# Synchronisation and layout rework of the two-layer GNN kernel: search scratch, node-product PSUM banks, Pool gather waits, padding edges

A Trainium2 kernel in raw Bass, reviewed for correctness before it was run.

## The reference

~~~python
import numpy as np
import jax
import jax.numpy as jnp
def _softmax(x, axis=-1):
    return jax.nn.softmax(x, axis=axis)
def _gelu(x):
    return jax.nn.gelu(x, approximate=True)
def _silu(x):
    return jax.nn.silu(x)
def _sigmoid(x):
    return jax.nn.sigmoid(x)
def _layernorm(x, axis=-1, eps=1e-05):
    m = jnp.mean(x, axis=axis, keepdims=True)
    v = jnp.var(x, axis=axis, keepdims=True)
    return (x - m) / jnp.sqrt(v + eps)
def _scatter_add(tgt, idx, src, axis=0):
    return tgt.at[idx].add(src)
def _segment_sum(src, seg, n):
    return jax.ops.segment_sum(src, seg, n)
kernel_name = 'mk_gnn_preln_d1_gnn_r8_1869bc'
def setup_inputs(seed: int=0):
    np.random.seed(seed)
    _w = jnp.asarray
    def _rec_inputs():
        import jax
        import jax.numpy as jnp
        _gk = jax.random.key(seed)
        x = -0.0001006 + 1 * jax.random.normal(jax.random.fold_in(_gk, 1), (6250, 96), jnp.float32)
        src = jax.random.randint(jax.random.fold_in(_gk, 2), (200000,), 0, 6250, jnp.int32)
        dst = jnp.minimum((6250 * jax.random.uniform(jax.random.fold_in(_gk, 3), (200000,)) ** 2.0).astype(jnp.int32), 49999)
        _o = jnp.argsort(dst, stable=True)
        src = src[_o]
        dst = dst[_o]
        edge_attr_32 = 0.000196303 + 1.00016 * jax.random.normal(jax.random.fold_in(_gk, 11), (200000, 32), jnp.float32)
        return (x, src, dst, edge_attr_32)
    x, src, dst, edge_attr_32 = _rec_inputs()
    def _L0_gnn_setup():
        import jax, jax.numpy as jnp
        import numpy as np
        N, E = (6250, 100000)
        DIN = DOUT = 96
        DE = 32
        def _egnn_conv(x, src, dst, edge_attr, W_msg, W_edge, W_root, b):
            msg = x[src] @ W_msg + edge_attr @ W_edge
            agg = jax.ops.segment_max(msg, dst, num_segments=x.shape[0])
            agg = jnp.where(jnp.isneginf(agg), 0.0, agg)
            return agg + x @ W_root + b
        key = jax.random.key(seed)
        ks = jax.random.split(key, 10)
        rn = lambda k, sh, sc: jax.random.normal(k, sh, jnp.float32) * sc
        return {'X': rn(ks[0], (N, DIN), 1.0), 'edge_index': jax.random.randint(ks[1], (2, E), 0, N, jnp.int32), 'edge_attr': rn(ks[2], (E, DE), 1.0), 'W1_msg': rn(ks[3], (DIN, DOUT), DIN ** (-0.5)), 'W1_edge': rn(ks[4], (DE, DOUT), DE ** (-0.5)), 'W1_root': rn(ks[5], (DIN, DOUT), DIN ** (-0.5)), 'b1': jnp.zeros((DOUT,), jnp.float32), 'W2_msg': rn(ks[6], (DOUT, DOUT), DOUT ** (-0.5)), 'W2_edge': rn(ks[7], (DE, DOUT), DE ** (-0.5)), 'W2_root': rn(ks[8], (DOUT, DOUT), DOUT ** (-0.5)), 'b2': jnp.zeros((DOUT,), jnp.float32)}
    _L0_gnn_all = _L0_gnn_setup()
    _L0_gnn_in = {k: v for k, v in _L0_gnn_all.items() if k in ('W1_msg', 'W1_edge', 'W1_root', 'b1', 'W2_msg', 'W2_edge', 'W2_root', 'b2')}
    del _L0_gnn_all
    return {'x': x, 'src': src, 'dst': dst, 'edge_attr_32': edge_attr_32, 'L0_gnn_W1_msg': _L0_gnn_in['W1_msg'], 'L0_gnn_W1_edge': _L0_gnn_in['W1_edge'], 'L0_gnn_W1_root': _L0_gnn_in['W1_root'], 'L0_gnn_b1': _L0_gnn_in['b1'], 'L0_gnn_W2_msg': _L0_gnn_in['W2_msg'], 'L0_gnn_W2_edge': _L0_gnn_in['W2_edge'], 'L0_gnn_W2_root': _L0_gnn_in['W2_root'], 'L0_gnn_b2': _L0_gnn_in['b2']}
def reference(x, src, dst, edge_attr_32, L0_gnn_W1_msg, L0_gnn_W1_edge, L0_gnn_W1_root, L0_gnn_b1, L0_gnn_W2_msg, L0_gnn_W2_edge, L0_gnn_W2_root, L0_gnn_b2):
    import jax
    import jax.numpy as jnp
    def _L0_gnn_ref(X, edge_index, edge_attr, W1_msg, W1_edge, W1_root, b1, W2_msg, W2_edge, W2_root, b2):
        import jax, jax.numpy as jnp
        import numpy as np
        N, E = (6250, 100000)
        DIN = DOUT = 96
        DE = 32
        def _egnn_conv(x, src, dst, edge_attr, W_msg, W_edge, W_root, b):
            msg = x[src] @ W_msg + edge_attr @ W_edge
            agg = jax.ops.segment_max(msg, dst, num_segments=x.shape[0])
            agg = jnp.where(jnp.isneginf(agg), 0.0, agg)
            return agg + x @ W_root + b
        src, dst = (edge_index[0], edge_index[1])
        c1 = jax.nn.leaky_relu(_egnn_conv(X, src, dst, edge_attr, W1_msg, W1_edge, W1_root, b1))
        c2 = jax.nn.leaky_relu(_egnn_conv(c1, src, dst, edge_attr, W2_msg, W2_edge, W2_root, b2))
        return c2
    edge_index = jnp.stack([src, dst])
    h = jnp.maximum(_layernorm(x, axis=-1), 0.0)
    x = x + _L0_gnn_ref(h, edge_index, edge_attr_32, L0_gnn_W1_msg, L0_gnn_W1_edge, L0_gnn_W1_root, L0_gnn_b1, L0_gnn_W2_msg, L0_gnn_W2_edge, L0_gnn_W2_root, L0_gnn_b2)
    return x
_drawn_inputs = setup_inputs
def setup_inputs(seed=0):
    import zlib
    import numpy as np
    out = dict(_drawn_inputs(seed))
    spreads = {'L0_gnn_b1': (0.0, 0.295), 'L0_gnn_b2': (0.0, 0.429)}
    factors = {}
    for name, (base, spread) in spreads.items():
        noise = np.random.default_rng([zlib.crc32(name.encode()), seed]).standard_normal(out[name].shape)
        drawn = base * np.exp(spread * noise) if base else spread * noise
        out[name] = jnp.asarray(drawn.astype(out[name].dtype))
    for name, factor in factors.items():
        out[name] = (out[name] * factor).astype(out[name].dtype)
    return out
~~~

## The kernel before

This version failed with a data race:

~~~text
RaceCondition: Single-core race (core 0)
WRITE(junk_act) without proper synchronization with prior op WRITE(junk_act) which is Activation instruction #1, but this WRITE is only synchronized with Activation instructions through #0.
Prior Instruction I-1160 : ACT Activation wait:S[mids_ready]>=1 out=[dt.float32@junk_act_set:[[448, 128], [1, 448]], dt.float32@signs_set:[[51, 128], [1, 1]]] in=[dt.int32@row_last_sb_set:[[448, 128], [1, 448]], dt.float32@node_mid_set:[[51, 128], [1, 1]], -1, 0] func=ActivationFunctionType.Sign  update:S[signs_ready]++1
Current Instruction I-1161 : ACT Activation out=[dt.float32@junk_act_set:[[448, 128], [1, 448]], dt.float32@signs_set+1:[[51, 128], [1, 1]]] in=[dt.int32@row_last_sb_set:[[448, 128], [1, 448]], dt.float32@node_mid_set+1:[[51, 128], [1, 1]], -1, 0] func=ActivationFunctionType.Sign  update:S[signs_ready]++1
~~~

~~~python
import concourse.bass as bass
from concourse import mybir
from contextlib import ExitStack
P = 128
N_NODES, N_EDGES, D, DE = 6250, 200000, 96, 32
NODE_CHUNK = 5
NODE_CHUNKS = 10
NODE_TILES = NODE_CHUNK * NODE_CHUNKS
NODE_ROWS = P * NODE_TILES
GROUP = 4
CHUNK_GROUPS = 7
CHUNK = GROUP * CHUNK_GROUPS
CHUNKS = 56
STEPS = CHUNK * CHUNKS
EDGE_ROWS = P * STEPS
ROUNDS = CHUNKS // 2
GROUPS = STEPS // GROUP
SEARCH = 448
SEARCH_COLS = NODE_TILES + 1
SEARCH_BATCH = 17
META = 2 * CHUNK + 1
assert SEARCH * SEARCH == EDGE_ROWS and SEARCH_COLS % SEARCH_BATCH == 0
BIG = 3.4e38
EPS = 1e-5
SLOPE = 0.01
def build(nc, x, meta, ea_t, dst_runs, prev_last, dst_rows, row_last, w_nodes, w_edges, biases, out):
    fp32, i32 = mybir.dt.float32, mybir.dt.int32
    ALU, ACT, AX = mybir.AluOpType, mybir.ActivationFunctionType, mybir.AxisListType
    y_table = nc.dram_tensor("y_table", (NODE_ROWS, D), fp32, kind="Internal").ap()
    maxima = nc.dram_tensor("maxima", (EDGE_ROWS + 1, D), fp32, kind="Internal").ap()
    maxima_runs = maxima[0:EDGE_ROWS, :].rearrange("(p t) d -> p (t d)", p=P)
    y_runs = y_table.rearrange("(p k) d -> p (k d)", p=P)
    with ExitStack() as ctx:
        def sb(name, shape, dt=fp32):
            return ctx.enter_context(nc.sbuf_tensor(name, shape, dt))
        def sem(name):
            return ctx.enter_context(nc.semaphore(name))
        x_sb = sb("x_sb", [P, NODE_TILES * D])
        root_sb = sb("root_sb", [P, NODE_TILES * D])
        ring = sb("ring", [P, 2 * CHUNK * D])
        squares = ring[:, 0:NODE_TILES * D]
        ea = sb("ea", [P, 2, CHUNK_GROUPS * P])
        meta_sb = sb("meta_sb", [P, 2, META], i32)
        same = sb("same", [P, 2, CHUNK])
        cut = sb("cut", [P, 2, CHUNK])
        dst_sb = sb("dst_sb", [P, STEPS], i32)
        prev_sb = sb("prev_sb", [P, 1], i32)
        rows_sb = sb("rows_sb", [P, SEARCH_COLS, SEARCH], i32)
        row_last_sb = sb("row_last_sb", [P, SEARCH], i32)
        junk_act = sb("junk_act", [P, SEARCH])
        junk_dve = sb("junk_dve", [P, STEPS])
        node_id_i = sb("node_id_i", [P, SEARCH_COLS], i32)
        node_id = sb("node_id", [P, SEARCH_COLS])
        node_mid = sb("node_mid", [P, SEARCH_COLS])
        signs = sb("signs", [P, SEARCH_COLS])
        row_f = sb("row_f", [P, SEARCH_COLS])
        row_i = sb("row_i", [P, SEARCH_COLS], i32)
        in_row = sb("in_row", [P, SEARCH_COLS])
        ends = sb("ends", [P, SEARCH_COLS])
        has_edges = sb("has_edges", [P, NODE_TILES])
        agg_row_f = sb("agg_row_f", [P, NODE_TILES])
        agg_row = sb("agg_row", [P, NODE_TILES], i32)
        agg_idx = sb("agg_idx", [P, 2, NODE_CHUNK], i32)
        agg = sb("agg", [P, 2, NODE_CHUNK * D])
        h = sb("h", [P, 2, NODE_CHUNK * D])
        hT = sb("hT", [D, 2, NODE_CHUNK * P])
        y_sb = sb("y_sb", [P, 2, NODE_CHUNK * D])
        pre = sb("pre", [P, 2, NODE_CHUNK * D])
        res = sb("res", [P, 2, NODE_CHUNK * D])
        stats = sb("stats", [P, 4, NODE_TILES])
        ident = sb("ident", [P, P])
        w_node_sb = sb("w_node_sb", [D, 2, 2 * D])
        w_edge_sb = sb("w_edge_sb", [P, 2, GROUP * D])
        bias_sb = sb("bias_sb", [P, 2, D])
        zero_row = sb("zero_row", [1, D])
        zero_state = sb("zero_state", [P, D])
        run_base_i = sb("run_base_i", [P, 1], i32)
        run_base = sb("run_base", [P, 1])
        dst_first = sb("dst_first", [P, 1])
        first_len = sb("first_len", [P, 1])
        goes_on = sb("goes_on", [P, 1])
        carry_cut = sb("carry_cut", [P, 1])
        one_segment = sb("one_segment", [P, 1])
        through = sb("through", [P, 1])
        through_cut = sb("through_cut", [P, D])
        through_cutT = sb("through_cutT", [D, P])
        patch_row_f = sb("patch_row_f", [P, 1])
        patch_row = sb("patch_row", [P, 1], i32)
        carryT = sb("carryT", [D, P + 1])
        patch_in = sb("patch_in", [P, D])
        patched = sb("patched", [P, D])
        psum = ctx.enter_context(nc.psum_tensor("psum", [P, 8 * 512], fp32))
        def edge_bank(g):
            return psum[:, 512 * g:512 * g + GROUP * D]
        hT_ps = psum[0:D, 0:NODE_CHUNK * P]
        def node_ps(half):
            return psum[:, 1024 + 1536 * half:2560 + 1536 * half].rearrange("p (k c) -> p k c", c=256)
        lastT_ps = psum[0:D, 3584:3584 + P]
        carry_ps = psum[:, 3584 + P:3584 + P + D]
        x_in = sem("x_in")
        ident_zeroed = sem("ident_zeroed")
        ident_ready = sem("ident_ready")
        blocks_zeroed = sem("blocks_zeroed")
        w_in = sem("w_in")
        zero_ready = sem("zero_ready")
        zero_stored = sem("zero_stored")
        search_in = sem("search_in")
        dst_in = sem("dst_in")
        pool_chain = sem("pool_chain")
        mids_ready = sem("mids_ready")
        signs_ready = sem("signs_ready")
        rows_found = sem("rows_found")
        rows_in = [sem(f"rows_in{b}") for b in range(SEARCH_COLS // SEARCH_BATCH)]
        dve_chain = sem("dve_chain")
        centred = sem("centred")
        squared = sem("squared")
        var_ready = sem("var_ready")
        std_ready = sem("std_ready")
        agg_rows_ready = sem("agg_rows_ready")
        through_ready = sem("through_ready")
        throughT_ready = sem("throughT_ready")
        throughT_copied = sem("throughT_copied")
        patch_row_ready = sem("patch_row_ready")
        h_ready = sem("h_ready")
        hT_ready = sem("hT_ready")
        hT_copied = sem("hT_copied")
        node_ready = sem("node_ready")
        y_copied = sem("y_copied")
        y_stored = [sem("y_stored0"), sem("y_stored1")]
        root_stored = sem("root_stored")
        meta_in = [sem("meta_in0"), sem("meta_in1")]
        ea_in = [sem("ea_in0"), sem("ea_in1")]
        gathered = [sem(f"gathered{s}") for s in range(2 * CHUNK_GROUPS)]
        edge_ready = sem("edge_ready")
        same_ready = sem("same_ready")
        cut_ready = sem("cut_ready")
        msg_ready = sem("msg_ready")
        steps_done = sem("steps_done")
        maxima_stored = [sem("maxima_stored0"), sem("maxima_stored1")]
        lastT_ready = sem("lastT_ready")
        carryT_ready = sem("carryT_ready")
        carry_ready = sem("carry_ready")
        patch_in_ready = sem("patch_in_ready")
        patched_ready = sem("patched_ready")
        patch_stored = sem("patch_stored")
        idx_ready = sem("idx_ready")
        agg_in = [sem("agg_in0"), sem("agg_in1")]
        pre_ready = sem("pre_ready")
        act_ready = sem("act_ready")
        res_ready = sem("res_ready")
        out_stored = [sem("out_stored0"), sem("out_stored1")]
        block = ctx.enter_context(nc.Block())
        def rounds(eng, layer, body):
            if layer == 0:
                body(0, 0)
                with eng.Fori(1, ROUNDS) as i:
                    body(i, i)
            else:
                with eng.Fori(0, ROUNDS) as i:
                    body(i, i + ROUNDS)
        def node_rounds(eng, stage, body):
            n = NODE_CHUNKS // 2
            if stage == 0:
                body(0, 0)
                with eng.Fori(1, n) as i:
                    body(i, i)
            else:
                with eng.Fori(0, n) as i:
                    body(i, i + n * stage)
        def past(n):
            return not (isinstance(n, int) and n < 1)
        def ring_chunk(half):
            return ring[:, half * CHUNK * D:(half + 1) * CHUNK * D]
        def ring_group(slot):
            return ring[:, slot * GROUP * D:(slot + 1) * GROUP * D]
        def ring_step(slot, j):
            at = (slot * GROUP + j) * D
            return ring[:, at:at + D]
        @block.sync
        def _(sp):
            sp.dma_start(row_last_sb[:, :], row_last.to_broadcast((P, SEARCH))).then_inc(search_in, 16)
            sp.dma_start(x_sb[:, :], x.rearrange("(p k) d -> p (k d)", p=P)).then_inc(x_in, 16)
            for layer in range(2):
                sp.dma_start(w_node_sb[:, layer, :], w_nodes[layer]).then_inc(w_in, 16)
                sp.dma_start(bias_sb[:, layer, :], biases[layer].to_broadcast((P, D))).then_inc(w_in, 16)
            sp.wait_ge(blocks_zeroed, 1)
            for layer in range(2):
                for j in range(GROUP):
                    sp.dma_start(w_edge_sb[j * DE:(j + 1) * DE, layer, j * D:(j + 1) * D],
                                 w_edges[layer]).then_inc(w_in, 16)
            sp.dma_start(dst_sb[:, :], dst_runs).then_inc(dst_in, 16)
            sp.dma_start(prev_sb[:, :], prev_last).then_inc(dst_in, 16)
            sp.wait_ge(zero_ready, 1)
            sp.dma_start(maxima[EDGE_ROWS:EDGE_ROWS + 1, :], zero_row[:, :]).then_inc(zero_stored, 16)
            def load_round(i, m):
                for half in range(2):
                    if past(m):
                        sp.wait_ge(steps_done, GROUP * CHUNK_GROUPS * (2 * m + half - 1))
                    sp.dma_start(meta_sb[:, half, :], meta[bass.ds(2 * i + half, 1), :, :]
                                 .rearrange("a p c -> (a p) c")).then_inc(meta_in[half], 16)
                    if past(m):
                        sp.wait_ge(edge_ready, CHUNK_GROUPS * (2 * m + half - 1))
                    sp.dma_start(ea[:, half, :], ea_t[bass.ds(2 * i + half, 1), :, :]
                                 .rearrange("a p c -> (a p) c")).then_inc(ea_in[half], 16)
            rounds(sp, 0, load_round)
            rounds(sp, 1, load_round)
            out_runs = out.rearrange("(p k) d -> p (k d)", p=P)
            def store_round(i, m):
                for half in range(2):
                    sp.wait_ge(res_ready, 2 * i + half + 1)
                    sp.dma_start(out_runs[:, bass.ds((2 * i + half) * (NODE_CHUNK * D), NODE_CHUNK * D)],
                                 res[:, half, :]).then_inc(out_stored[half], 16)
            node_rounds(sp, 2, store_round)
            for half in range(2):
                sp.wait_ge(out_stored[half], 16 * (NODE_CHUNKS // 2))
        @block.gpsimd
        def _(pool):
            links = [0]
            def link(ins):
                links[0] += 1
                ins.then_inc(pool_chain, 1)
                pool.wait_ge(pool_chain, links[0])
            link(pool.iota(node_id_i[:, :], pattern=[[1, SEARCH_COLS]], base=-1, channel_multiplier=NODE_TILES))
            link(pool.tensor_copy(node_id[:, :], node_id_i[:, :]))
            pool.tensor_scalar(node_mid[:, :], node_id[:, :], 0.5, None, ALU.add).then_inc(mids_ready, 1)
            link(pool.iota(run_base_i[:, :], pattern=[[0, 1]], base=0, channel_multiplier=STEPS))
            pool.tensor_copy(run_base[:, :], run_base_i[:, :]).then_inc(mids_ready, 1)
            pool.memset(w_edge_sb[:, :, :], 0.0).then_inc(blocks_zeroed, 1)
            pool.memset(zero_row[:, :], 0.0).then_inc(zero_ready, 1)
            pool.memset(ident[:, :], 0.0).then_inc(ident_zeroed, 1)
            pool.wait_ge(ident_zeroed, 1)
            pool.affine_select(out=ident[:, :], in_=ident[:, :], compare_op=ALU.not_equal, fill=1.0,
                               base=0, pattern=[[-1, P]], channel_multiplier=1).then_inc(ident_ready, 1)
            for b in range(SEARCH_COLS // SEARCH_BATCH):
                cols = slice(b * SEARCH_BATCH, (b + 1) * SEARCH_BATCH)
                pool.wait_ge(signs_ready, (b + 1) * SEARCH_BATCH)
                pool.tensor_scalar(row_f[:, cols], signs[:, cols], 0.5, SEARCH / 2,
                                   ALU.mult, ALU.add).then_inc(rows_found, 1)
                pool.wait_ge(rows_found, 2 * b + 1)
                pool.tensor_copy(row_i[:, cols], row_f[:, cols]).then_inc(rows_found, 1)
                pool.wait_ge(rows_found, 2 * b + 2)
                for k in range(b * SEARCH_BATCH, (b + 1) * SEARCH_BATCH):
                    pool.indirect_dma_start(
                        out=rows_sb[:, k, :], out_offset=None, in_=dst_rows[:, :],
                        in_offset=bass.IndirectOffsetOnAxis(ap=row_i[:, k:k + 1], axis=0),
                    ).then_inc(rows_in[b], 16)
            def gather_edges(layer):
                for half in range(2):
                    pool.wait_ge(y_stored[half], 16 * (NODE_CHUNKS // 2) * (layer + 1))
                def gather_round(i, m):
                    for half in range(2):
                        pool.wait_ge(meta_in[half], 16 * (m + 1))
                        if past(m):
                            pool.wait_ge(maxima_stored[half], 16 * m)
                            pool.wait_ge(steps_done, GROUP * (CHUNK_GROUPS * (2 * m + half - 1) + 1))
                        for g in range(CHUNK_GROUPS):
                            slot = half * CHUNK_GROUPS + g
                            for j in range(GROUP):
                                t = g * GROUP + j
                                pool.indirect_dma_start(
                                    out=ring_step(slot, j), out_offset=None, in_=y_table[:, :],
                                    in_offset=bass.IndirectOffsetOnAxis(ap=meta_sb[:, half, t:t + 1], axis=0),
                                ).then_inc(gathered[slot], 16)
                rounds(pool, layer, gather_round)
            def patch_runs(layer):
                for half in range(2):
                    pool.wait_ge(maxima_stored[half], 16 * ROUNDS * (layer + 1))
                pool.wait_ge(patch_row_ready, 1)
                if layer:
                    pool.wait_ge(patch_stored, 16 * layer)
                pool.indirect_dma_start(
                    out=patch_in[:, :], out_offset=None, in_=maxima[:, :],
                    in_offset=bass.IndirectOffsetOnAxis(ap=patch_row[:, 0:1], axis=0),
                ).then_inc(patch_in_ready, 16)
                pool.wait_ge(patched_ready, layer + 1)
                pool.indirect_dma_start(
                    out=maxima[:, :], out_offset=bass.IndirectOffsetOnAxis(ap=patch_row[:, 0:1], axis=0),
                    in_=patched[:, :], in_offset=None,
                ).then_inc(patch_stored, 16)
                pool.wait_ge(patch_stored, 16 * (layer + 1))
            def gather_aggregates(layer):
                pool.wait_ge(agg_rows_ready, 1)
                pool.wait_ge(zero_stored, 16)
                def agg_round(i, m):
                    n = m - NODE_CHUNKS // 2
                    for half in range(2):
                        wait_free(n, half)
                        pool.tensor_copy(agg_idx[:, half, :],
                                         agg_row[:, bass.ds((2 * i + half) * NODE_CHUNK, NODE_CHUNK)]
                                         ).then_inc(idx_ready, 1)
                        pool.wait_ge(idx_ready, 2 * n + half + 1)
                        for k in range(NODE_CHUNK):
                            pool.indirect_dma_start(
                                out=agg[:, half, k * D:(k + 1) * D], out_offset=None, in_=maxima[:, :],
                                in_offset=bass.IndirectOffsetOnAxis(ap=agg_idx[:, half, k:k + 1], axis=0),
                            ).then_inc(agg_in[half], 16)
                def wait_free(n, half):
                    if past(n):
                        pool.wait_ge(pre_ready, 2 * n + half - 1)
                r = NODE_CHUNKS // 2
                if layer == 0:
                    agg_round(0, r)
                    with pool.Fori(1, r) as i:
                        agg_round(i, i + r)
                else:
                    with pool.Fori(0, r) as i:
                        agg_round(i, i + 2 * r)
            for layer in range(2):
                gather_edges(layer)
                patch_runs(layer)
                gather_aggregates(layer)
        @block.scalar
        def _(act):
            act.wait_ge(search_in, 16)
            act.wait_ge(mids_ready, 1)
            for k in range(SEARCH_COLS):
                nc.scalar.activation(junk_act[:, :], row_last_sb[:, :], ACT.Sign, scale=-1.0,
                                     bias=node_mid[:, k:k + 1], accum_out=signs[:, k:k + 1]).then_inc(signs_ready, 1)
                if k == SEARCH_BATCH:
                    act.wait_ge(centred, 1)
                    nc.scalar.activation(squares, root_sb[:, :], ACT.Square).then_inc(squared, 1)
            act.wait_ge(var_ready, 1)
            nc.scalar.activation(stats[:, 2, :], stats[:, 1, :], ACT.Sqrt).then_inc(std_ready, 1)
            act.wait_ge(throughT_ready, 1)
            nc.scalar.copy(through_cutT[:, :], lastT_ps).then_inc(throughT_copied, 1)
            def node_copies(stage):
                def copy_round(i, m):
                    for half in range(2):
                        n = 2 * m + half
                        act.wait_ge(hT_ready, n + 1)
                        if past(m):
                            act.wait_ge(node_ready, n - 1)
                        nc.scalar.copy(hT[:, half, :], hT_ps).then_inc(hT_copied, 1)
                        act.wait_ge(node_ready, n + 1)
                        if past(m):
                            act.wait_ge(y_stored[half], 16 * m)
                        nc.scalar.copy(y_sb[:, half, :].rearrange("p (k c) -> p k c", c=D),
                                       node_ps(half)[:, 0:NODE_CHUNK, 0:D]).then_inc(y_copied, 1)
                        act.wait_ge(y_copied, n + 1)
                        act.dma_start(y_runs[:, bass.ds((2 * i + half) * (NODE_CHUNK * D), NODE_CHUNK * D)],
                                      y_sb[:, half, :]).then_inc(y_stored[half], 16)
                node_rounds(act, stage, copy_round)
            def store_maxima(layer):
                def store_round(i, m):
                    for half in range(2):
                        act.wait_ge(steps_done, CHUNK * (2 * m + half + 1))
                        act.dma_start(maxima_runs[:, bass.ds((2 * i + half) * (CHUNK * D), CHUNK * D)],
                                      ring_chunk(half)).then_inc(maxima_stored[half], 16)
                rounds(act, layer, store_round)
            for layer in range(2):
                node_copies(layer)
                store_maxima(layer)
            for half in range(2):
                act.wait_ge(maxima_stored[half], 16 * ROUNDS * 2)
        @block.vector
        def _(dve):
            links = [0]
            def link(ins):
                links[0] += 1
                ins.then_inc(dve_chain, 1)
                dve.wait_ge(dve_chain, links[0])
            def tiles(ap):
                return ap.rearrange("p (k c) -> p k c", c=D)
            def per_tile(ap, n=NODE_TILES):
                return ap.unsqueeze(2).to_broadcast((P, n, D))
            mean, var, std, rstd = (stats[:, s, :] for s in range(4))
            dve.wait_ge(x_in, 16)
            link(nc.vector.tensor_reduce(mean, tiles(x_sb[:, :]), axis=AX.X, op=ALU.add))
            link(nc.vector.tensor_scalar(mean, mean, 1.0 / D, None, ALU.mult))
            nc.vector.tensor_tensor(tiles(root_sb[:, :]), tiles(x_sb[:, :]), per_tile(mean),
                                    ALU.subtract).then_inc(centred, 1)
            dve.wait_ge(squared, 1)
            link(nc.vector.tensor_reduce(var, tiles(squares), axis=AX.X, op=ALU.add))
            nc.vector.tensor_scalar(var, var, 1.0 / D, EPS, ALU.mult, ALU.add).then_inc(var_ready, 1)
            dve.wait_ge(std_ready, 1)
            link(nc.vector.reciprocal(rstd, std))
            dve.wait_ge(dst_in, 32)
            dve.wait_ge(mids_ready, 2)
            link(nc.vector.tensor_copy(dst_first[:, :], dst_sb[:, 0:1]))
            link(nc.vector.tensor_scalar(junk_dve[:, :], dst_sb[:, :], dst_first[:, 0:1], 0.0, ALU.is_equal,
                                         ALU.add, accum_out=first_len[:, :]))
            link(nc.vector.tensor_tensor(goes_on[:, :], prev_sb[:, :], dst_first[:, :], ALU.is_equal))
            link(nc.vector.tensor_scalar(carry_cut[:, :], goes_on[:, :], -1.0, BIG, ALU.add, ALU.mult))
            link(nc.vector.tensor_scalar(one_segment[:, :], first_len[:, :], float(STEPS), None, ALU.is_equal))
            link(nc.vector.tensor_tensor(through[:, :], goes_on[:, :], one_segment[:, :], ALU.mult))
            link(nc.vector.tensor_scalar(through[:, :], through[:, :], -1.0, BIG, ALU.add, ALU.mult))
            nc.vector.tensor_copy(through_cut[:, :], through[:, 0:1].to_broadcast((P, D))).then_inc(through_ready, 1)
            link(nc.vector.scalar_tensor_tensor(patch_row_f[:, :], first_len[:, :], -1.0, run_base[:, :],
                                                ALU.add, ALU.add))
            nc.vector.tensor_copy(patch_row[:, :], patch_row_f[:, :]).then_inc(patch_row_ready, 1)
            link(nc.vector.memset(carryT[:, 0:1], 0.0))
            link(nc.vector.memset(zero_state[:, :], 0.0))
            def root_terms(stage, i, m):
                for half in range(2):
                    dve.wait_ge(node_ready, 2 * m + half + 1)
                    nc.vector.tensor_tensor(
                        tiles(root_sb[:, bass.ds((2 * i + half) * (NODE_CHUNK * D), NODE_CHUNK * D)]),
                        node_ps(half)[:, 0:NODE_CHUNK, D:2 * D],
                        bias_sb[:, stage, :].unsqueeze(1).to_broadcast((P, NODE_CHUNK, D)),
                        ALU.add).then_inc(root_stored, 1)
            def norm_round(i, m):
                for half in range(2):
                    if past(m):
                        dve.wait_ge(hT_ready, 2 * m + half - 1)
                    nc.vector.scalar_tensor_tensor(
                        tiles(h[:, half, :]),
                        tiles(root_sb[:, bass.ds((2 * i + half) * (NODE_CHUNK * D), NODE_CHUNK * D)]), 0.0,
                        per_tile(stats[:, 3, bass.ds((2 * i + half) * NODE_CHUNK, NODE_CHUNK)], NODE_CHUNK),
                        ALU.max, ALU.mult).then_inc(h_ready, 1)
                root_terms(0, i, m)
            def find_ends():
                for k in range(SEARCH_COLS):
                    if k % SEARCH_BATCH == 0:
                        dve.wait_ge(rows_in[k // SEARCH_BATCH], 16 * SEARCH_BATCH)
                    ins = nc.vector.tensor_scalar(junk_dve[:, 0:SEARCH], rows_sb[:, k, :], node_id[:, k:k + 1],
                                                  0.0, ALU.is_le, ALU.add, accum_out=in_row[:, k:k + 1])
                    link(ins)
                link(nc.vector.scalar_tensor_tensor(ends[:, :], row_f[:, :], float(SEARCH), in_row[:, :],
                                                    ALU.mult, ALU.add))
                link(nc.vector.tensor_tensor(has_edges[:, :], ends[:, 1:], ends[:, 0:NODE_TILES], ALU.is_gt))
                link(nc.vector.scalar_tensor_tensor(agg_row_f[:, :], ends[:, 1:], -1.0 - EDGE_ROWS,
                                                    has_edges[:, :], ALU.add, ALU.mult))
                link(nc.vector.tensor_scalar(agg_row_f[:, :], agg_row_f[:, :], float(EDGE_ROWS), None, ALU.add))
                nc.vector.tensor_copy(agg_row[:, :], agg_row_f[:, :]).then_inc(agg_rows_ready, 1)
            def reduce_edges(layer):
                def edge_round(i, m):
                    for half in range(2):
                        dve.wait_ge(meta_in[half], 16 * (m + 1))
                        nc.vector.tensor_tensor(same[:, half, :], meta_sb[:, half, CHUNK:2 * CHUNK],
                                                meta_sb[:, half, CHUNK + 1:META], ALU.is_equal).then_inc(same_ready, 1)
                        dve.wait_ge(same_ready, 2 * m + half + 1)
                        nc.vector.tensor_scalar(cut[:, half, :], same[:, half, :], -1.0, BIG,
                                                ALU.add, ALU.mult).then_inc(cut_ready, 1)
                        dve.wait_ge(cut_ready, 2 * m + half + 1)
                        for g in range(CHUNK_GROUPS):
                            slot = half * CHUNK_GROUPS + g
                            n = CHUNK_GROUPS * (2 * m + half) + g
                            dve.wait_ge(gathered[slot], 16 * GROUP * (m + 1))
                            dve.wait_ge(edge_ready, n + 1)
                            nc.vector.tensor_tensor(ring_group(slot), ring_group(slot), edge_bank(g),
                                                    ALU.add).then_inc(msg_ready, 1)
                            dve.wait_ge(msg_ready, n + 1)
                            for j in range(GROUP):
                                before = slot * GROUP + j - 1
                                prev = ring_step(0, before % (2 * CHUNK))
                                if past(GROUP * n + j):
                                    dve.wait_ge(steps_done, GROUP * n + j)
                                else:
                                    prev = zero_state[:, :]
                                nc.vector.scalar_tensor_tensor(
                                    ring_step(slot, j), prev, cut[:, half, g * GROUP + j:g * GROUP + j + 1],
                                    ring_step(slot, j), ALU.add, ALU.max).then_inc(steps_done, 1)
                rounds(dve, layer, edge_round)
            def carry_runs(layer):
                dve.wait_ge(lastT_ready, layer + 1)
                dve.wait_ge(throughT_copied, 1)
                nc.vector.tensor_tensor_scan(carryT[:, 1:P + 1], through_cutT[:, :], lastT_ps, 0.0,
                                             ALU.add, ALU.max).then_inc(carryT_ready, 1)
                dve.wait_ge(carry_ready, layer + 1)
                dve.wait_ge(patch_in_ready, 16 * (layer + 1))
                nc.vector.scalar_tensor_tensor(patched[:, :], carry_ps, carry_cut[:, 0:1], patch_in[:, :],
                                               ALU.add, ALU.max).then_inc(patched_ready, 1)
            def update(stage):
                def update_round(i, m):
                    n = m - NODE_CHUNKS // 2
                    for half in range(2):
                        cols = bass.ds((2 * i + half) * (NODE_CHUNK * D), NODE_CHUNK * D)
                        c = 2 * n + half
                        dve.wait_ge(agg_in[half], 16 * NODE_CHUNK * (n + 1))
                        nc.vector.tensor_tensor(pre[:, half, :], agg[:, half, :], root_sb[:, cols],
                                                ALU.add).then_inc(pre_ready, 1)
                        dve.wait_ge(pre_ready, c + 1)
                        if stage == 1:
                            dve.wait_ge(hT_ready, 2 * m + half - 1)
                        nc.vector.scalar_tensor_tensor(
                            h[:, half, :], pre[:, half, :], SLOPE, pre[:, half, :],
                            ALU.mult, ALU.max).then_inc(h_ready if stage == 1 else act_ready, 1)
                        if stage == 2:
                            dve.wait_ge(act_ready, 2 * i + half + 1)
                            free_res(i, half)
                            nc.vector.tensor_tensor(res[:, half, :], h[:, half, :], x_sb[:, cols],
                                                    ALU.add).then_inc(res_ready, 1)
                    if stage == 1:
                        root_terms(1, i, m)
                def free_res(i, half):
                    if past(i):
                        dve.wait_ge(out_stored[half], 16 * i)
                r = NODE_CHUNKS // 2
                if stage == 2:
                    update_round(0, 2 * r)
                    with dve.Fori(1, r) as i:
                        update_round(i, i + 2 * r)
                else:
                    node_rounds(dve, stage, update_round)
            node_rounds(dve, 0, norm_round)
            find_ends()
            reduce_edges(0)
            carry_runs(0)
            update(1)
            reduce_edges(1)
            carry_runs(1)
            update(2)
        @block.tensor
        def _(pe):
            pe.wait_ge(ident_ready, 1)
            pe.wait_ge(w_in, 16 * (4 + 2 * GROUP))
            pe.wait_ge(through_ready, 1)
            nc.tensor.transpose(lastT_ps, through_cut[:, :], ident[:, :]).then_inc(throughT_ready, 1)
            def node_products(stage):
                def product_round(i, m):
                    for half in range(2):
                        n = 2 * m + half
                        pe.wait_ge(h_ready, n + 1)
                        if past(n):
                            pe.wait_ge(hT_copied, n)
                        for k in range(NODE_CHUNK):
                            last = nc.tensor.transpose(hT_ps[:, k * P:(k + 1) * P],
                                                       h[:, half, k * D:(k + 1) * D], ident[:, :])
                        last.then_inc(hT_ready, 1)
                        pe.wait_ge(hT_copied, n + 1)
                        if past(m):
                            pe.wait_ge(y_copied, n - 1)
                            pe.wait_ge(root_stored, n - 1)
                        for k in range(NODE_CHUNK):
                            last = nc.tensor.matmul(node_ps(half)[:, k, 0:2 * D], hT[:, half, k * P:(k + 1) * P],
                                                    w_node_sb[:, stage, :], start=True, stop=True)
                        last.then_inc(node_ready, 1)
                node_rounds(pe, stage, product_round)
            def edge_products(layer):
                for_nodes = NODE_CHUNKS * (layer + 1)
                pe.wait_ge(y_copied, for_nodes)
                pe.wait_ge(root_stored, for_nodes)
                def edge_round(i, m):
                    for half in range(2):
                        pe.wait_ge(ea_in[half], 16 * (m + 1))
                        for g in range(CHUNK_GROUPS):
                            n = CHUNK_GROUPS * (2 * m + half) + g
                            if past(n - CHUNK_GROUPS + 1):
                                pe.wait_ge(msg_ready, n - CHUNK_GROUPS + 1)
                            nc.tensor.matmul(edge_bank(g), ea[:, half, g * P:(g + 1) * P],
                                             w_edge_sb[:, layer, :], start=True, stop=True).then_inc(edge_ready, 1)
                rounds(pe, layer, edge_round)
            def carry_transposes(layer):
                pe.wait_ge(steps_done, STEPS * (layer + 1))
                if layer:
                    pe.wait_ge(patched_ready, layer)
                nc.tensor.transpose(lastT_ps, ring_step(2 * CHUNK_GROUPS - 1, GROUP - 1),
                                    ident[:, :]).then_inc(lastT_ready, 1)
                pe.wait_ge(carryT_ready, layer + 1)
                nc.tensor.transpose(carry_ps, carryT[:, 0:P], ident[0:D, 0:D]).then_inc(carry_ready, 1)
                pe.wait_ge(patched_ready, layer + 1)
            for layer in range(2):
                node_products(layer)
                edge_products(layer)
                carry_transposes(layer)
def kernel(**inputs):
    import numpy as np
    import concourse.bacc as bacc
    from concourse.bass_utils import run_bass_kernel_spmd
    def get(name):
        return np.asarray(inputs[name])
    x = np.zeros((NODE_ROWS, D), np.float32)
    x[:N_NODES] = get("x")
    src = np.zeros(EDGE_ROWS, np.int32)
    src[:N_EDGES] = get("src")
    dst = np.full(EDGE_ROWS, N_NODES, np.int32)
    dst[:N_EDGES] = get("dst")
    ea = np.zeros((EDGE_ROWS, DE), np.float32)
    ea[:N_EDGES] = get("edge_attr_32")
    before = np.full(EDGE_ROWS, -1, np.int32)
    before.reshape(P, STEPS)[:, 1:] = dst.reshape(P, STEPS)[:, :-1]
    prev_last = np.full((P, 1), -1, np.int32)
    prev_last[1:, 0] = dst.reshape(P, STEPS)[:-1, -1]
    by_chunk = lambda a: a.reshape(P, CHUNKS, CHUNK).transpose(1, 0, 2)
    meta = np.concatenate([by_chunk(src), by_chunk(before)[:, :, :1], by_chunk(dst)], axis=2)
    ea_t = ea.reshape(P, CHUNKS, CHUNK_GROUPS, GROUP, DE).transpose(1, 3, 4, 2, 0)
    dst_rows = dst.reshape(SEARCH, SEARCH)
    arrays = {
        "x_rows": x,
        "meta": meta,
        "ea_t": ea_t.reshape(CHUNKS, GROUP * DE, CHUNK_GROUPS * P),
        "dst_runs": dst.reshape(P, STEPS),
        "prev_last": prev_last,
        "dst_rows": dst_rows,
        "row_last": dst_rows[:, -1].reshape(1, SEARCH),
        "w_node1": np.concatenate([get("L0_gnn_W1_msg"), get("L0_gnn_W1_root")], axis=1),
        "w_node2": np.concatenate([get("L0_gnn_W2_msg"), get("L0_gnn_W2_root")], axis=1),
        "w_edge1": get("L0_gnn_W1_edge"),
        "w_edge2": get("L0_gnn_W2_edge"),
        "bias1": get("L0_gnn_b1").reshape(1, D),
        "bias2": get("L0_gnn_b2").reshape(1, D),
    }
    arrays = {name: np.ascontiguousarray(a) for name, a in arrays.items()}
    nc = bacc.Bacc("TRN2", target_bir_lowering=False, num_devices=1)
    ap = {name: nc.dram_tensor(name, a.shape, mybir.dt.from_np(a.dtype), kind="ExternalInput").ap()
          for name, a in arrays.items()}
    out = nc.dram_tensor("out", (NODE_ROWS, D), mybir.dt.float32, kind="ExternalOutput").ap()
    build(nc, ap["x_rows"], ap["meta"], ap["ea_t"], ap["dst_runs"], ap["prev_last"], ap["dst_rows"],
          ap["row_last"], [ap["w_node1"], ap["w_node2"]], [ap["w_edge1"], ap["w_edge2"]],
          [ap["bias1"], ap["bias2"]], out)
    r = run_bass_kernel_spmd(nc, [arrays], core_ids=[0])
    return r.results[0]["out"][:N_NODES]
~~~

## The change

The rework gives the ScalarE search loop two alternating scratch halves, with a wait on the activation two steps back, so the discarded outputs no longer overlap unsynchronised. It puts the message and root products of each node chunk in separate PSUM banks, so ScalarE can copy one while VectorE reads the other. Explicit nops carry the Pool waits ahead of the looped indirect gathers. Padding edges move to a destination past every node row, so the row search always lands inside the table.

~~~diff
--- before.py
+++ after.py
@@ -46,10 +46,10 @@
         dst_sb = sb("dst_sb", [P, STEPS], i32)
         prev_sb = sb("prev_sb", [P, 1], i32)
         rows_sb = sb("rows_sb", [P, SEARCH_COLS, SEARCH], i32)
         row_last_sb = sb("row_last_sb", [P, SEARCH], i32)
-        junk_act = sb("junk_act", [P, SEARCH])
-        junk_dve = sb("junk_dve", [P, STEPS])
+        junk_act = sb("junk_act", [P, 2, SEARCH], mybir.dt.bfloat16)
+        junk_dve = sb("junk_dve", [P, STEPS], mybir.dt.bfloat16)
         node_id_i = sb("node_id_i", [P, SEARCH_COLS], i32)
         node_id = sb("node_id", [P, SEARCH_COLS])
         node_mid = sb("node_mid", [P, SEARCH_COLS])
         signs = sb("signs", [P, SEARCH_COLS])
@@ -92,10 +92,11 @@
         psum = ctx.enter_context(nc.psum_tensor("psum", [P, 8 * 512], fp32))
         def edge_bank(g):
             return psum[:, 512 * g:512 * g + GROUP * D]
         hT_ps = psum[0:D, 0:NODE_CHUNK * P]
-        def node_ps(half):
-            return psum[:, 1024 + 1536 * half:2560 + 1536 * half].rearrange("p (k c) -> p k c", c=256)
+        def node_ps(half, term):
+            bank = 2 + 2 * half + term
+            return psum[:, 512 * bank:512 * bank + NODE_CHUNK * D]
         lastT_ps = psum[0:D, 3584:3584 + P]
         carry_ps = psum[:, 3584 + P:3584 + P + D]
         x_in = sem("x_in")
         ident_zeroed = sem("ident_zeroed")
@@ -252,8 +253,9 @@
                         pool.wait_ge(meta_in[half], 16 * (m + 1))
                         if past(m):
                             pool.wait_ge(maxima_stored[half], 16 * m)
                             pool.wait_ge(steps_done, GROUP * (CHUNK_GROUPS * (2 * m + half - 1) + 1))
+                        pool.nop(nofuse=True)
                         for g in range(CHUNK_GROUPS):
                             slot = half * CHUNK_GROUPS + g
                             for j in range(GROUP):
                                 t = g * GROUP + j
@@ -288,8 +290,9 @@
                         pool.tensor_copy(agg_idx[:, half, :],
                                          agg_row[:, bass.ds((2 * i + half) * NODE_CHUNK, NODE_CHUNK)]
                                          ).then_inc(idx_ready, 1)
                         pool.wait_ge(idx_ready, 2 * n + half + 1)
+                        pool.nop(nofuse=True)
                         for k in range(NODE_CHUNK):
                             pool.indirect_dma_start(
                                 out=agg[:, half, k * D:(k + 1) * D], out_offset=None, in_=maxima[:, :],
                                 in_offset=bass.IndirectOffsetOnAxis(ap=agg_idx[:, half, k:k + 1], axis=0),
@@ -313,9 +316,11 @@
         def _(act):
             act.wait_ge(search_in, 16)
             act.wait_ge(mids_ready, 1)
             for k in range(SEARCH_COLS):
-                nc.scalar.activation(junk_act[:, :], row_last_sb[:, :], ACT.Sign, scale=-1.0,
+                if k >= 2:
+                    act.wait_ge(signs_ready, k - 1)
+                nc.scalar.activation(junk_act[:, k % 2, :], row_last_sb[:, :], ACT.Sign, scale=-1.0,
                                      bias=node_mid[:, k:k + 1], accum_out=signs[:, k:k + 1]).then_inc(signs_ready, 1)
                 if k == SEARCH_BATCH:
                     act.wait_ge(centred, 1)
                     nc.scalar.activation(squares, root_sb[:, :], ACT.Square).then_inc(squared, 1)
@@ -333,10 +338,9 @@
                         nc.scalar.copy(hT[:, half, :], hT_ps).then_inc(hT_copied, 1)
                         act.wait_ge(node_ready, n + 1)
                         if past(m):
                             act.wait_ge(y_stored[half], 16 * m)
-                        nc.scalar.copy(y_sb[:, half, :].rearrange("p (k c) -> p k c", c=D),
-                                       node_ps(half)[:, 0:NODE_CHUNK, 0:D]).then_inc(y_copied, 1)
+                        nc.scalar.copy(y_sb[:, half, :], node_ps(half, 0)).then_inc(y_copied, 1)
                         act.wait_ge(y_copied, n + 1)
                         act.dma_start(y_runs[:, bass.ds((2 * i + half) * (NODE_CHUNK * D), NODE_CHUNK * D)],
                                       y_sb[:, half, :]).then_inc(y_stored[half], 16)
                 node_rounds(act, stage, copy_round)
@@ -394,9 +398,9 @@
                 for half in range(2):
                     dve.wait_ge(node_ready, 2 * m + half + 1)
                     nc.vector.tensor_tensor(
                         tiles(root_sb[:, bass.ds((2 * i + half) * (NODE_CHUNK * D), NODE_CHUNK * D)]),
-                        node_ps(half)[:, 0:NODE_CHUNK, D:2 * D],
+                        tiles(node_ps(half, 1)),
                         bias_sb[:, stage, :].unsqueeze(1).to_broadcast((P, NODE_CHUNK, D)),
                         ALU.add).then_inc(root_stored, 1)
             def norm_round(i, m):
                 for half in range(2):
@@ -521,10 +525,12 @@
                         if past(m):
                             pe.wait_ge(y_copied, n - 1)
                             pe.wait_ge(root_stored, n - 1)
                         for k in range(NODE_CHUNK):
-                            last = nc.tensor.matmul(node_ps(half)[:, k, 0:2 * D], hT[:, half, k * P:(k + 1) * P],
-                                                    w_node_sb[:, stage, :], start=True, stop=True)
+                            for term in range(2):
+                                last = nc.tensor.matmul(
+                                    node_ps(half, term)[:, k * D:(k + 1) * D], hT[:, half, k * P:(k + 1) * P],
+                                    w_node_sb[:, stage, term * D:(term + 1) * D], start=True, stop=True)
                         last.then_inc(node_ready, 1)
                 node_rounds(pe, stage, product_round)
             def edge_products(layer):
                 for_nodes = NODE_CHUNKS * (layer + 1)
@@ -562,9 +568,9 @@
     x = np.zeros((NODE_ROWS, D), np.float32)
     x[:N_NODES] = get("x")
     src = np.zeros(EDGE_ROWS, np.int32)
     src[:N_EDGES] = get("src")
-    dst = np.full(EDGE_ROWS, N_NODES, np.int32)
+    dst = np.full(EDGE_ROWS, NODE_ROWS, np.int32)
     dst[:N_EDGES] = get("dst")
     ea = np.zeros((EDGE_ROWS, DE), np.float32)
     ea[:N_EDGES] = get("edge_attr_32")
     before = np.full(EDGE_ROWS, -1, np.int32)
~~~

## The check

The check is the build for the chip, then a run in the instruction-level simulator with its race detector on. The run must end, and the outputs must be finite and agree with the reference within bounds. The ways it can end:

A. it passes
B. a data race: two accesses to the same memory (SBUF, PSUM or DRAM) that nothing orders, a PSUM bank conflict among them
C. a semaphore race: a wait that different increments can meet, or an increment or clear that is not ordered with a wait and can change what the wait sees
D. deadlock or hang: instructions wait on each other for ever, whether the build finds the cycle, the simulator stops, or the run times out
E. NaN or inf turns up in an output or on the way
F. wrong values: finite, but they differ from the reference by more than the check allows
G. a read of memory that was never written or still holds another tile's data, or an access out of bounds
H. the build refuses the kernel: no space, an operand or instruction that the hardware rules do not allow, or a check of the builder such as low-precision accumulation
I. the chip stops the program with an error

## The review, before the run

**Search scratch.** Activation k writes `junk_act[:, k % 2, :]`, last written by activation k-2. That one brings `signs_ready` to k-1, which is the value in `act.wait_ge(signs_ready, k - 1)`. For k=2 the wait is 1. `signs` columns are distinct. Pool waits for 17, 34 and 51, and there are 51 increments from one in-order engine. The reported overlap is closed.

**bf16 scratch.** `junk_act` and `junk_dve` are never read, and they hold only ±1 or 0/1. The accumulators `signs`, `first_len` and `in_row` stay fp32. A residual risk is a builder rule or simulator that ties accumulation to the output dtype. SBUF comes to about 208,700 bytes per partition. That is below 208 KiB and about 3 KiB less than before.

**PSUM.** `node_ps(half, term)` uses banks 2 and 3 for half 0, and 4 and 5 for half 1, with 480 of 512 columns each.
- ScalarE reads term 0 and VectorE reads term 1, so the banks differ.
- `node_ready` rises after all ten matmuls of a chunk.
- PE reuses a half only after `y_copied` and `root_stored` reach n-1, which means chunk n-2 was read by both.
- Each matmul is its own start/stop group on its own columns, so clearing the bank's bits loses no data.
- `hT_ps` (banks 0 and 1) is guarded by `hT_copied`.
- Edge banks 0–6 wait for `y_copied` and `root_stored` at 10 or 20, then for `msg_ready` at n-6.
- Bank 7 alternates through `throughT_copied`, `carryT_ready`, `carry_ready` and `patched_ready`.

**Ring.** The gather of chunk c waits for `maxima_stored[half]` at 16m and for four steps of chunk c-1. The last reader of chunk c-2's final step is therefore done. In layer 1, half 1 waits for 1572 steps, which half 0's already issued gathers supply, so there is no cycle. The first step of layer 1 reads the old step 55, but `cut` is -BIG there.

**Semaphores with several DMAs.** `gathered[slot]` waits for 64 per round, `agg_in` for 80, `rows_in[b]` for 272 and `w_in` for 192. Each is the full total. The next batch on any of them is issued only after a consumer has waited. `meta_in`, `ea_in`, `y_stored`, `maxima_stored` and `out_stored` are split by half, with one transfer in flight each.

**VectorE reuse.** `pre`, `h`, `cut`, `same` and `root_sb` are rewritten only after a wait on a later VectorE instruction or a path through PE. For example, `pre_ready` at c+1 covers everything before chunk c's add.

**Search bounds.** With padding at 6400 and the largest node id 6399, the last entry of row 447 exceeds every midpoint. `row_i` is then at most 447. The old padding of 6250 gave 448 for nodes from 6250 up. `ends` reaches 200000, and empty nodes point at row `EDGE_ROWS`, which is zero.

**Numerics.** BIG is 3.4e38, below the fp32 maximum, and adding ordinary values keeps it finite. `through_cut` goes through a PE transpose. Node 0 gets about 2,500 edges, so it covers run 0 and part of run 1; the scan and patch handle that. Slope 0.01 and eps match the reference.

**Initialisation.** All 6400 `y_table` rows and all `maxima` rows are written before they are read.

**Least trust.** `patch_runs(0)` names `maxima[:, :]` in both indirect DMAs, while `zero_stored` is awaited only later, in `gather_aggregates`. The actual rows are at most `EDGE_ROWS - 1`, so the bytes are disjoint from the zero row. A detector that counts the whole indirect operand, and does not order SP's DMAs by queue, would report a race here. The search gathers follow `pool.wait_ge(rows_found, 2 * b + 2)` without the nop that the looped gathers got. Program order on the sequencer should still cover all 17.

The changed waits add no new cycle: every awaited value has its producer earlier in some engine's order.

Chances: A 55%, B 17%, C 3%, D 5%, E 4%, F 6%, G 3%, H 6%, I 1%.

Forecast: A.

## The result

The version passed the check.

## Why

The earlier run stopped on `junk_act`: two Sign activations wrote the same bytes and nothing made the second wait for the first. Activation k now writes `junk_act[:, k % 2, :]`, so its nearest earlier rival is activation k-2. `act.wait_ge(signs_ready, k - 1)` is met once activations 0 to k-2 have finished; for k=2 the value is 1, and for k=50 it is 49. A wait for k-2 would have left the rival unordered and should bring back the same kind of report (not run).

The second half needs room. By count, the declared tensors take about 208,630 bytes per partition. The Trainium skill's SBUF page gives roughly 208 KiB, 212,992 bytes. Two fp32 halves beside an fp32 `junk_dve` would come to about 213,560 (not run). The bf16 scratch avoids that, and the accumulators that are read (`signs`, `first_len`, `in_row`) stay fp32.

After `node_ready`, ScalarE and VectorE read a chunk's products with no order between them. In the old layout both read columns of the same banks. Now `bank = 2 + 2 * half + term` gives banks 2 and 4 to the ScalarE copy and 3 and 5 to the VectorE add, each 480 of 512 columns. PE refills a half only after `y_copied` and `root_stored` reach n-1, so chunk n-2 has been read by both. Every product is a single matmul with `start=True, stop=True`. A later start in the bank therefore clears no sum that is still growing.

The padding value decides whether the row search stays in range. The largest node id is 127·50+49 = 6399, with midpoint 6399.5. The 704 padding edges fill row 447 and the last 256 places of row 446. With `np.full(EDGE_ROWS, NODE_ROWS, np.int32)` both rows end in 6400, so `row_i` is at most 446. For the last nodes, 446·448+192 = 200000, the true edge count. With padding 6250, every node from 6250 up would count all 448 rows and index row 448 of a 448-row table. Midpoints at .5 also keep Sign from ever returning 0.

The unchanged parts held as well. The gather into a ring half waits for four steps of the preceding chunk, past the one step that reads the old half's end. In layer 1, half 1 waits for 28·56+4 = 1572, which half 0's gathers, already issued, make reachable. The first step of layer 1 reads an old state, but `before` is -1 there, so `cut` is -3.4e38 and the state loses the max.

Several things are not settled. No run shows the new version with the bank split, the padding change or the nops left out, so only the need to order `junk_act` is proved. What `pool.nop(nofuse=True)` contributes cannot be read from the result. `patch_runs(0)` runs before any wait on `zero_stored`; the indices cannot pass 200703, the row just before the zero row. The pass does not tell whether the detector followed those rows or found an order elsewhere.

## On a chip

The Trainium skill's PSUM page says that two engines on one bank and quadrant at once raise an error and can return wrong data, reads against reads included; for the two readers of the node products the bank split meets this by the code's bank arithmetic, but no chip run is shown. Real DMA completion order also remains open; nothing shown measures it for this kernel.

## The review in hindsight

The forecast of A was right. Three pieces of counting carried it: `signs_ready` at k-1 covers activation k-2, the two readers of the node products land in different banks, and padding at 6400 keeps the row search inside the table. The review also saw that the old padding gave row 448, a second weakness, in gathers that the earlier run had not reached when it stopped.

Its bound "`row_i` is then at most 447" is safe but loose. Row 446 also ends in padding, so the true maximum is 446.

The place named for least trust, `patch_runs(0)` ahead of the wait on `zero_stored`, did not trip the detector. The review's own argument, that the rows stop at `EDGE_ROWS - 1` and the bytes are disjoint, was sound. It said openly that the outcome depended on how the detector treats an indirect operand and on whether it orders SP's DMAs by queue.

## What to carry to other kernels

An engine's own program order did not satisfy the race detector for two writes to a discarded output. When such scratch is split into n parts, check that the wait value covers the instruction n steps back, and count the bytes the extra part costs.
When two engines read one matmul result at the same time, compare their bank numbers, not just their columns. When padding values feed a search, work out the index for the largest padded key as well as for the real ones.
